# First full version of the DLRM tower kernel: embedding gathers, pairwise kernel-product interaction with a hi/lo float32r split, and the three-layer top MLP, in raw Bass with hand-written semaphores

A Trainium2 kernel in raw Bass, reviewed for correctness before it was run.

## The reference

~~~python
import numpy as np
import jax
import jax.numpy as jnp
def _softmax(x, axis=-1):
    return jax.nn.softmax(x, axis=axis)
def _gelu(x):
    return jax.nn.gelu(x, approximate=True)
def _silu(x):
    return jax.nn.silu(x)
def _sigmoid(x):
    return jax.nn.sigmoid(x)
def _layernorm(x, axis=-1, eps=1e-05):
    m = jnp.mean(x, axis=axis, keepdims=True)
    v = jnp.var(x, axis=axis, keepdims=True)
    return (x - m) / jnp.sqrt(v + eps)
def _scatter_add(tgt, idx, src, axis=0):
    return tgt.at[idx].add(src)
def _segment_sum(src, seg, n):
    return jax.ops.segment_sum(src, seg, n)
kernel_name = 'mk_dlrm_tower_d1_rec_r8_4aaaaa'
def setup_inputs(seed: int=0):
    np.random.seed(seed)
    _w = jnp.asarray
    def _rec_inputs():
        import jax
        import jax.numpy as jnp
        _tk = jax.random.key(seed)
        dense_ctx = jax.random.normal(jax.random.fold_in(_tk, 190), (512, 16), jnp.float32)
        ids = jnp.stack([jax.random.randint(jax.random.fold_in(_tk, 200 + f), (512,), 0, v, jnp.int32) for f, v in enumerate([1000, 1250, 125000, 1000, 1000, 125000, 125000, 1250, 12500, 1250, 1000, 1000, 12500, 12500, 1000, 12500, 1250, 12500, 1000, 1000, 1000, 1250, 1250, 1250, 12500, 1000, 1250, 12500, 1250, 1000, 1000, 1250])], axis=1)
        tbl_0 = 0.05 * jax.random.normal(jax.random.fold_in(_tk, 500 + 0), (1000, 64), jnp.float32)
        tbl_1 = 0.05 * jax.random.normal(jax.random.fold_in(_tk, 500 + 1), (1250, 64), jnp.float32)
        tbl_2 = 0.05 * jax.random.normal(jax.random.fold_in(_tk, 500 + 2), (125000, 64), jnp.float32)
        tbl_3 = 0.05 * jax.random.normal(jax.random.fold_in(_tk, 500 + 3), (1000, 64), jnp.float32)
        tbl_4 = 0.05 * jax.random.normal(jax.random.fold_in(_tk, 500 + 4), (1000, 64), jnp.float32)
        tbl_5 = 0.05 * jax.random.normal(jax.random.fold_in(_tk, 500 + 5), (125000, 64), jnp.float32)
        tbl_6 = 0.05 * jax.random.normal(jax.random.fold_in(_tk, 500 + 6), (125000, 64), jnp.float32)
        tbl_7 = 0.05 * jax.random.normal(jax.random.fold_in(_tk, 500 + 7), (1250, 64), jnp.float32)
        tbl_8 = 0.05 * jax.random.normal(jax.random.fold_in(_tk, 500 + 8), (12500, 64), jnp.float32)
        tbl_9 = 0.05 * jax.random.normal(jax.random.fold_in(_tk, 500 + 9), (1250, 64), jnp.float32)
        tbl_10 = 0.05 * jax.random.normal(jax.random.fold_in(_tk, 500 + 10), (1000, 64), jnp.float32)
        tbl_11 = 0.05 * jax.random.normal(jax.random.fold_in(_tk, 500 + 11), (1000, 64), jnp.float32)
        tbl_12 = 0.05 * jax.random.normal(jax.random.fold_in(_tk, 500 + 12), (12500, 64), jnp.float32)
        tbl_13 = 0.05 * jax.random.normal(jax.random.fold_in(_tk, 500 + 13), (12500, 64), jnp.float32)
        tbl_14 = 0.05 * jax.random.normal(jax.random.fold_in(_tk, 500 + 14), (1000, 64), jnp.float32)
        tbl_15 = 0.05 * jax.random.normal(jax.random.fold_in(_tk, 500 + 15), (12500, 64), jnp.float32)
        tbl_16 = 0.05 * jax.random.normal(jax.random.fold_in(_tk, 500 + 16), (1250, 64), jnp.float32)
        tbl_17 = 0.05 * jax.random.normal(jax.random.fold_in(_tk, 500 + 17), (12500, 64), jnp.float32)
        tbl_18 = 0.05 * jax.random.normal(jax.random.fold_in(_tk, 500 + 18), (1000, 64), jnp.float32)
        tbl_19 = 0.05 * jax.random.normal(jax.random.fold_in(_tk, 500 + 19), (1000, 64), jnp.float32)
        tbl_20 = 0.05 * jax.random.normal(jax.random.fold_in(_tk, 500 + 20), (1000, 64), jnp.float32)
        tbl_21 = 0.05 * jax.random.normal(jax.random.fold_in(_tk, 500 + 21), (1250, 64), jnp.float32)
        tbl_22 = 0.05 * jax.random.normal(jax.random.fold_in(_tk, 500 + 22), (1250, 64), jnp.float32)
        tbl_23 = 0.05 * jax.random.normal(jax.random.fold_in(_tk, 500 + 23), (1250, 64), jnp.float32)
        tbl_24 = 0.05 * jax.random.normal(jax.random.fold_in(_tk, 500 + 24), (12500, 64), jnp.float32)
        tbl_25 = 0.05 * jax.random.normal(jax.random.fold_in(_tk, 500 + 25), (1000, 64), jnp.float32)
        tbl_26 = 0.05 * jax.random.normal(jax.random.fold_in(_tk, 500 + 26), (1250, 64), jnp.float32)
        tbl_27 = 0.05 * jax.random.normal(jax.random.fold_in(_tk, 500 + 27), (12500, 64), jnp.float32)
        tbl_28 = 0.05 * jax.random.normal(jax.random.fold_in(_tk, 500 + 28), (1250, 64), jnp.float32)
        tbl_29 = 0.05 * jax.random.normal(jax.random.fold_in(_tk, 500 + 29), (1000, 64), jnp.float32)
        tbl_30 = 0.05 * jax.random.normal(jax.random.fold_in(_tk, 500 + 30), (1000, 64), jnp.float32)
        tbl_31 = 0.05 * jax.random.normal(jax.random.fold_in(_tk, 500 + 31), (1250, 64), jnp.float32)
        _rk = jax.random.fold_in(_tk, 7)
        W_top1 = 0.0441942 * jax.random.normal(jax.random.fold_in(_tk, 801), (512, 512), jnp.float32)
        W_top2 = 0.0441942 * jax.random.normal(jax.random.fold_in(_tk, 802), (512, 256), jnp.float32)
        W_top3 = 0.0625 * jax.random.normal(jax.random.fold_in(_tk, 803), (256, 1), jnp.float32)
        b_top1 = jnp.zeros((512,), jnp.float32)
        b_top2 = jnp.zeros((256,), jnp.float32)
        return (dense_ctx, ids, tbl_0, tbl_1, tbl_2, tbl_3, tbl_4, tbl_5, tbl_6, tbl_7, tbl_8, tbl_9, tbl_10, tbl_11, tbl_12, tbl_13, tbl_14, tbl_15, tbl_16, tbl_17, tbl_18, tbl_19, tbl_20, tbl_21, tbl_22, tbl_23, tbl_24, tbl_25, tbl_26, tbl_27, tbl_28, tbl_29, tbl_30, tbl_31, W_top1, b_top1, W_top2, b_top2, W_top3)
    dense_ctx, ids, tbl_0, tbl_1, tbl_2, tbl_3, tbl_4, tbl_5, tbl_6, tbl_7, tbl_8, tbl_9, tbl_10, tbl_11, tbl_12, tbl_13, tbl_14, tbl_15, tbl_16, tbl_17, tbl_18, tbl_19, tbl_20, tbl_21, tbl_22, tbl_23, tbl_24, tbl_25, tbl_26, tbl_27, tbl_28, tbl_29, tbl_30, tbl_31, W_top1, b_top1, W_top2, b_top2, W_top3 = _rec_inputs()
    def _L0_rec_setup():
        import jax, jax.numpy as jnp
        import numpy as np
        B, F, E = (512, 32, 64)
        P = F * (F - 1) // 2
        key = jax.random.key(seed)
        k1, k2 = jax.random.split(key)
        x = jax.random.normal(k1, (B, F, E), dtype=jnp.float32)
        kernel = jax.random.normal(k2, (E, P, E), dtype=jnp.float32) * 0.05
        return {'x': x, 'kernel': kernel}
    _L0_rec_all = _L0_rec_setup()
    _L0_rec_in = {k: v for k, v in _L0_rec_all.items() if k in ('kernel',)}
    del _L0_rec_all
    return {'dense_ctx': dense_ctx, 'ids': ids, 'tbl_0': tbl_0, 'tbl_1': tbl_1, 'tbl_2': tbl_2, 'tbl_3': tbl_3, 'tbl_4': tbl_4, 'tbl_5': tbl_5, 'tbl_6': tbl_6, 'tbl_7': tbl_7, 'tbl_8': tbl_8, 'tbl_9': tbl_9, 'tbl_10': tbl_10, 'tbl_11': tbl_11, 'tbl_12': tbl_12, 'tbl_13': tbl_13, 'tbl_14': tbl_14, 'tbl_15': tbl_15, 'tbl_16': tbl_16, 'tbl_17': tbl_17, 'tbl_18': tbl_18, 'tbl_19': tbl_19, 'tbl_20': tbl_20, 'tbl_21': tbl_21, 'tbl_22': tbl_22, 'tbl_23': tbl_23, 'tbl_24': tbl_24, 'tbl_25': tbl_25, 'tbl_26': tbl_26, 'tbl_27': tbl_27, 'tbl_28': tbl_28, 'tbl_29': tbl_29, 'tbl_30': tbl_30, 'tbl_31': tbl_31, 'W_top1': W_top1, 'b_top1': b_top1, 'W_top2': W_top2, 'b_top2': b_top2, 'W_top3': W_top3, 'L0_rec_kernel': _L0_rec_in['kernel']}
def reference(dense_ctx, ids, tbl_0, tbl_1, tbl_2, tbl_3, tbl_4, tbl_5, tbl_6, tbl_7, tbl_8, tbl_9, tbl_10, tbl_11, tbl_12, tbl_13, tbl_14, tbl_15, tbl_16, tbl_17, tbl_18, tbl_19, tbl_20, tbl_21, tbl_22, tbl_23, tbl_24, tbl_25, tbl_26, tbl_27, tbl_28, tbl_29, tbl_30, tbl_31, W_top1, b_top1, W_top2, b_top2, W_top3, L0_rec_kernel):
    import jax
    import jax.numpy as jnp
    def _L0_rec_ref(x, kernel):
        import jax, jax.numpy as jnp
        import numpy as np
        B, F, E = (512, 32, 64)
        P = F * (F - 1) // 2
        nf = x.shape[1]
        row_idx, col_idx = np.triu_indices(nf, k=1)
        p = x[:, row_idx, :]
        q = x[:, col_idx, :]
        kp = jnp.einsum('bpe,fpe,bpf->bp', p, kernel, q)
        return kp
    e = jnp.stack([tbl_0[ids[:, 0]], tbl_1[ids[:, 1]], tbl_2[ids[:, 2]], tbl_3[ids[:, 3]], tbl_4[ids[:, 4]], tbl_5[ids[:, 5]], tbl_6[ids[:, 6]], tbl_7[ids[:, 7]], tbl_8[ids[:, 8]], tbl_9[ids[:, 9]], tbl_10[ids[:, 10]], tbl_11[ids[:, 11]], tbl_12[ids[:, 12]], tbl_13[ids[:, 13]], tbl_14[ids[:, 14]], tbl_15[ids[:, 15]], tbl_16[ids[:, 16]], tbl_17[ids[:, 17]], tbl_18[ids[:, 18]], tbl_19[ids[:, 19]], tbl_20[ids[:, 20]], tbl_21[ids[:, 21]], tbl_22[ids[:, 22]], tbl_23[ids[:, 23]], tbl_24[ids[:, 24]], tbl_25[ids[:, 25]], tbl_26[ids[:, 26]], tbl_27[ids[:, 27]], tbl_28[ids[:, 28]], tbl_29[ids[:, 29]], tbl_30[ids[:, 30]], tbl_31[ids[:, 31]]], axis=1)
    z = _L0_rec_ref(e, L0_rec_kernel)
    z = z.reshape(z.shape[0], -1)
    h = jnp.concatenate([z, dense_ctx], axis=1)
    h = jnp.maximum(h @ W_top1 + b_top1, 0.0)
    h = jnp.maximum(h @ W_top2 + b_top2, 0.0)
    y = h @ W_top3
    return y
_drawn_inputs = setup_inputs
def setup_inputs(seed=0):
    import zlib
    import numpy as np
    out = dict(_drawn_inputs(seed))
    spreads = {'b_top1': (0.0, 0.1), 'b_top2': (0.0, 0.1)}
    factors = {'tbl_0': 6.37,
     'tbl_1': 6.31,
     'tbl_2': 5.505,
     'tbl_3': 5.902,
     'tbl_4': 4.687,
     'tbl_5': 6.459,
     'tbl_6': 5.924,
     'tbl_7': 4.968,
     'tbl_8': 5.727,
     'tbl_9': 5.947,
     'tbl_10': 5.967,
     'tbl_11': 5.584,
     'tbl_12': 5.427,
     'tbl_13': 5.474,
     'tbl_14': 5.997,
     'tbl_15': 5.775,
     'tbl_16': 5.206,
     'tbl_17': 6.178,
     'tbl_18': 5.108,
     'tbl_19': 5.574,
     'tbl_20': 5.434,
     'tbl_21': 5.707,
     'tbl_22': 6.203,
     'tbl_23': 6.355,
     'tbl_24': 6.065,
     'tbl_25': 5.671,
     'tbl_26': 5.757,
     'tbl_27': 5.57,
     'tbl_28': 5.836,
     'tbl_29': 5.726,
     'tbl_30': 5.491,
     'tbl_31': 6.456}
    for name, (base, spread) in spreads.items():
        noise = np.random.default_rng([zlib.crc32(name.encode()), seed]).standard_normal(out[name].shape)
        drawn = base * np.exp(spread * noise) if base else spread * noise
        out[name] = jnp.asarray(drawn.astype(out[name].dtype))
    for name, factor in factors.items():
        out[name] = (out[name] * factor).astype(out[name].dtype)
    return out
~~~

## The kernel

A first version; none has passed the check yet.

The kernel gathers 32 embedding fields, turns them to embedding-major layout on TensorE, and computes all 496 pairwise bilinear interactions as 256 stationary tiles that each hold up to two pairs sharing one left field. To keep fp32 accuracy at float32r speed, embeddings and pair weights are split into high and low parts, with an embedding's two parts stacked over the 128 partitions. VectorE multiplies each product by the right-hand fields, selector matmuls reduce over the embedding into z rows, and a placement matmul puts the dense features into the unused rows. The first layer's weight rows are permuted to match, and the MLP runs from SBUF at the end, reusing the interaction's PSUM banks.

~~~python
from contextlib import ExitStack
import concourse.bass as bass
import numpy as np
from concourse import mybir
F32 = mybir.dt.float32
F32R = mybir.dt.float32r
I32 = mybir.dt.int32
U32 = mybir.dt.uint32
ALU = mybir.AluOpType
ACT = mybir.ActivationFunctionType
P = 128
BATCH, FIELDS, EMB, DENSE = 512, 32, 64, 16
N1, N2 = 512, 256
BT = BATCH // P
BLOCKS = FIELDS // 2
TILES = [(i, m) for m in range(BLOCKS) for i in range(2 * m + 1)]
STEPS = len(TILES) // 2
GROUP = 64
GROUPS = len(TILES) // GROUP
CHUNK = 8
CHUNKS = len(TILES) // CHUNK
CW = CHUNK * P
CS = CHUNK // 2
NT = 3
NW = 4
NG = 3
NR = 3
NK = 5
SEL = 62
C_EYE, C_SEL, C_PLACE = 0, P, P + SEL
C_ALL = C_PLACE + GROUPS * P
def pair_index(i, j):
    return i * (FIELDS - 1) - i * (i - 1) // 2 + (j - i - 1)
def z_row(tile, half):
    g, t = divmod(tile, GROUP)
    return g, 32 * (t % 4) + 2 * (t // 4) + half
def block_steps(m):
    return m * m // 2
def tower_kernel(nc, dense_t, ids, tables, w1, b1, w2, b2, w3, pairs, consts, out):
    turn_ahead = lambda m: 0 if m < 7 else 5
    lo_ahead = lambda m: 0 if m < 7 else 4
    turn_at = {}
    x_lo_at = {}
    for m in range(BLOCKS):
        turn_at.setdefault(block_steps(m) - turn_ahead(m), []).append(m)
        x_lo_at.setdefault(block_steps(m) - lo_ahead(m), []).append(m)
    k_lo_at = {}
    k_hi_at = {}
    for c in range(CHUNKS):
        k_lo_at.setdefault(max(0, CS * (c - NK + 2)), []).append(c)
        k_hi_at.setdefault(max(0, CS * (c - NK + 2) - 2), []).append(c)
    with ExitStack() as ctx:
        def sb(name, shape, dt=F32):
            return ctx.enter_context(nc.sbuf_tensor(name, shape, dt))
        def psum(name, shape):
            return ctx.enter_context(nc.psum_tensor(name, shape, F32))
        def sem(name):
            return ctx.enter_context(nc.semaphore(name))
        cst = sb("cst", [P, C_ALL])
        eye = cst[:, C_EYE:C_EYE + P]
        ids_sb = sb("ids_sb", [P, BT, FIELDS], I32)
        dense_sb = sb("dense_sb", [DENSE, BATCH])
        gathered = sb("gathered", [P, NG, BT, 2 * EMB])
        xt = sb("xt", [P, BLOCKS, BATCH])
        xs = sb("xs", [P, FIELDS, BATCH], F32R)
        k_raw = sb("k_raw", [P, NR, CW])
        k_hi = sb("k_hi", [P, NK, CW], F32R)
        k_lo = sb("k_lo", [P, NK, CW], F32R)
        weighted = sb("weighted", [P, NW, 2, BATCH])
        z_sb = sb("z_sb", [P, GROUPS, BATCH])
        w1_sb = sb("w1_sb", [P, GROUPS, N1])
        w2_sb = sb("w2_sb", [P, N1 // P, N2])
        w3_sb = sb("w3_sb", [P, N2 // P])
        b1_sb = sb("b1_sb", [P, N1 // P])
        b2_sb = sb("b2_sb", [P, N2 // P])
        h1 = xt[:, 0:N1 // P, :]
        h2 = xt[:, N1 // P:N1 // P + N2 // P, :]
        y_sb = xt[0:1, N1 // P + N2 // P, :]
        product = psum("product", [P, NT, 2, BATCH])
        z_ps = psum("z_ps", [P, BATCH])
        turned = psum("turned", [P, BATCH])
        ids_in = sem("ids_in")
        cst_in = sem("cst_in")
        dense_in = sem("dense_in")
        weights_in = sem("weights_in")
        raw_in = [sem(f"raw_in{r}") for r in range(NR)]
        block_in = [sem(f"block_in{g}") for g in range(NG)]
        block_turned = sem("block_turned")
        block_hi = sem("block_hi")
        block_lo = sem("block_lo")
        chunk_hi = sem("chunk_hi")
        chunk_lo = sem("chunk_lo")
        products_done = sem("products_done")
        weighted_done = sem("weighted_done")
        sums_done = sem("sums_done")
        z_copied = sem("z_copied")
        h1_done = sem("h1_done")
        h1_ready = sem("h1_ready")
        h2_done = sem("h2_done")
        h2_ready = sem("h2_ready")
        y_done = sem("y_done")
        y_ready = sem("y_ready")
        y_out = sem("y_out")
        def weighting_in1(s):
            m0, m1 = TILES[2 * s][1], TILES[2 * s + 1][1]
            if m0 == m1:
                return xt[:, m0:m0 + 1, :].to_broadcast([P, 2, BATCH])
            return xt[:, m0:m0 + 2, :]
        with nc.Block() as block:
            @block.sync
            def _(sp):
                sp.dma_start(ids_sb[:, :, :], ids.rearrange("(t p) f -> p t f", p=P)).then_inc(ids_in, 16)
                for c in range(CHUNKS):
                    if c >= NR:
                        sp.wait_ge(chunk_lo, c - NR + 1)
                    for half in range(2):
                        sp.dma_start(k_raw[64 * half:64 * half + 64, c % NR, :],
                                     pairs[:, c * CW:(c + 1) * CW]).then_inc(raw_in[c % NR], 16)
                    if c == 0:
                        sp.dma_start(cst[:, :], consts).then_inc(cst_in, 16)
                        sp.dma_start(dense_sb[:, :], dense_t).then_inc(dense_in, 16)
                    if c == NK:
                        sp.dma_start(w1_sb[:, :, :], w1.rearrange("(g p) n -> p g n", p=P)).then_inc(weights_in, 16)
                        sp.dma_start(w2_sb[:, :, :], w2.rearrange("(g p) n -> p g n", p=P)).then_inc(weights_in, 16)
                        sp.dma_start(w3_sb[:, :], w3).then_inc(weights_in, 16)
                        sp.dma_start(b1_sb[:, :], b1).then_inc(weights_in, 16)
                        sp.dma_start(b2_sb[:, :], b2).then_inc(weights_in, 16)
                sp.wait_ge(y_ready, 1)
                sp.dma_start(out, y_sb).then_inc(y_out, 16)
                sp.wait_ge(y_out, 16)
            @block.gpsimd
            def _(pool):
                pool.wait_ge(ids_in, 16)
                for m in range(BLOCKS):
                    if m >= NG:
                        pool.wait_ge(block_turned, m - NG + 1)
                    for field in (2 * m, 2 * m + 1):
                        for t in range(BT):
                            pool.indirect_dma_start(
                                gathered[:, m % NG, t, (field % 2) * EMB:(field % 2 + 1) * EMB], None,
                                tables[field],
                                bass.IndirectOffsetOnAxis(ap=ids_sb[:, t, field:field + 1].bitcast(U32), axis=0),
                            ).then_inc(block_in[m % NG], 16)
            @block.tensor
            def _(pe):
                def turn_block(m):
                    pe.wait_ge(block_in[m % NG], 2 * BT * 16 * (m // NG + 1))
                    if m >= 1:
                        pe.wait_ge(block_hi, m)
                        pe.wait_ge(block_lo, m)
                    for t in range(BT):
                        mm = pe.transpose(turned[:, t * P:(t + 1) * P], gathered[:, m % NG, t, :], eye)
                    mm.then_inc(block_turned, 1)
                def products(s):
                    if s % CS == 0:
                        pe.wait_ge(chunk_hi, s // CS + 1)
                        pe.wait_ge(chunk_lo, s // CS + 1)
                    if s >= NT:
                        pe.wait_ge(weighted_done, s - NT + 1)
                    for y in range(2):
                        t = 2 * s + y
                        i, m = TILES[t]
                        if i == 0:
                            pe.wait_ge(block_hi, m + 1)
                            pe.wait_ge(block_lo, m + 1)
                        col = slice((t % CHUNK) * P, (t % CHUNK + 1) * P)
                        slot = (t // CHUNK) % NK
                        pe.matmul(product[:, s % NT, y, :], k_hi[:, slot, col], xs[:, i, :],
                                  start=True, stop=False)
                        mm = pe.matmul(product[:, s % NT, y, :], k_lo[:, slot, col], xs[:, i, :],
                                       start=False, stop=True)
                    mm.then_inc(products_done, 1)
                def sums(q):
                    g, at = divmod(q, GROUP // 4)
                    if at == 0:
                        if g >= 1:
                            pe.wait_ge(z_copied, g)
                        else:
                            pe.wait_ge(dense_in, 16)
                        pe.matmul(z_ps[:, :], cst[0:DENSE, C_PLACE + g * P:C_PLACE + (g + 1) * P],
                                  dense_sb[:, :], start=True, stop=False, skip_group_check=True)
                    pe.wait_ge(weighted_done, 2 * q + 2)
                    for c in range(4):
                        mm = pe.matmul(z_ps[32 * c:32 * c + 32, :],
                                       cst[:, C_SEL + 30 - 2 * at:C_SEL + 62 - 2 * at],
                                       weighted[:, (2 * q + c // 2) % NW, c % 2, :],
                                       start=False, stop=(at == GROUP // 4 - 1), skip_group_check=True)
                    mm.then_inc(sums_done, 1)
                pe.wait_ge(cst_in, 16)
                for s in range(STEPS):
                    for m in turn_at.get(s, ()):
                        turn_block(m)
                    products(s)
                    if s % 2 == 1 and s >= 3:
                        sums((s - 3) // 2)
                sums(STEPS // 2 - 1)
                pe.wait_ge(weights_in, 5 * 16)
                pe.wait_ge(weighted_done, STEPS)
                layer_ps = [product[:, n // 2, n % 2, :] for n in range(2 * NT)]
                pe.wait_ge(z_copied, GROUPS)
                for n in range(N1 // P):
                    for g in range(GROUPS):
                        mm = pe.matmul(layer_ps[n], w1_sb[:, g, n * P:(n + 1) * P], z_sb[:, g, :],
                                       start=(g == 0), stop=(g == GROUPS - 1))
                    mm.then_inc(h1_done, 1)
                for n in range(N2 // P):
                    for g in range(N1 // P):
                        if n == 0:
                            pe.wait_ge(h1_ready, g + 1)
                        mm = pe.matmul(layer_ps[4 + n], w2_sb[:, g, n * P:(n + 1) * P], h1[:, g, :],
                                       start=(g == 0), stop=(g == N1 // P - 1))
                    mm.then_inc(h2_done, 1)
                for g in range(N2 // P):
                    pe.wait_ge(h2_ready, g + 1)
                    mm = pe.matmul(layer_ps[0][0:1, :], w3_sb[:, g:g + 1], h2[:, g, :],
                                   start=(g == 0), stop=(g == N2 // P - 1))
                mm.then_inc(y_done, 1)
            @block.scalar
            def _(act):
                def block_hi_parts(m):
                    act.wait_ge(block_turned, m + 1)
                    act.activation(xs[0:64, 2 * m, :], turned[0:64, :], ACT.Copy)
                    act.activation(xs[64:128, 2 * m + 1, :], turned[64:128, :], ACT.Copy)
                    act.activation(xt[:, m, :], turned[:, :], ACT.Copy).then_inc(block_hi, 1)
                def chunk_hi_part(c):
                    act.wait_ge(raw_in[c % NR], 32 * (c // NR + 1))
                    if c >= NK:
                        act.wait_ge(products_done, CS * (c - NK + 1))
                    act.activation(k_hi[:, c % NK, :], k_raw[:, c % NR, :], ACT.Copy).then_inc(chunk_hi, 1)
                def copy_z(g):
                    act.wait_ge(sums_done, (g + 1) * GROUP // 4)
                    act.activation(z_sb[:, g, :], z_ps[:, :], ACT.Copy).then_inc(z_copied, 1)
                for s in range(STEPS):
                    for c in k_hi_at.get(s, ()):
                        chunk_hi_part(c)
                    for m in turn_at.get(s, ()):
                        block_hi_parts(m)
                    if s % (GROUP // 2) == 4 and s > 4:
                        copy_z(s // (GROUP // 2) - 1)
                copy_z(GROUPS - 1)
                act.wait_ge(weights_in, 5 * 16)
                for n in range(N1 // P):
                    act.wait_ge(h1_done, n + 1)
                    act.activation(h1[:, n, :], product[:, n // 2, n % 2, :], ACT.Relu,
                                   bias=b1_sb[:, n:n + 1]).then_inc(h1_ready, 1)
                for n in range(N2 // P):
                    act.wait_ge(h2_done, n + 1)
                    act.activation(h2[:, n, :], product[:, 2, n, :], ACT.Relu,
                                   bias=b2_sb[:, n:n + 1]).then_inc(h2_ready, 1)
                act.wait_ge(y_done, 1)
                act.activation(y_sb, product[0:1, 0, 0, :], ACT.Copy).then_inc(y_ready, 1)
            @block.vector
            def _(dve):
                def block_lo_parts(m):
                    dve.wait_ge(block_hi, m + 1)
                    dve.tensor_tensor(xs[64:128, 2 * m, :], turned[0:64, :],
                                      xs[0:64, 2 * m, :].bitcast(F32), ALU.subtract)
                    dve.tensor_tensor(xs[0:64, 2 * m + 1, :], turned[64:128, :],
                                      xs[64:128, 2 * m + 1, :].bitcast(F32), ALU.subtract).then_inc(block_lo, 1)
                def chunk_lo_part(c):
                    dve.wait_ge(chunk_hi, c + 1)
                    dve.tensor_tensor(k_lo[:, c % NK, :], k_raw[:, c % NR, :],
                                      k_hi[:, c % NK, :].bitcast(F32), ALU.subtract).then_inc(chunk_lo, 1)
                def weighting(s):
                    dve.wait_ge(products_done, s + 1)
                    if s >= NW:
                        dve.wait_ge(sums_done, (s - NW) // 2 + 1)
                    dve.tensor_tensor(weighted[:, s % NW, :, :], product[:, s % NT, :, :],
                                      weighting_in1(s), ALU.mult).then_inc(weighted_done, 1)
                for s in range(STEPS):
                    for c in k_lo_at.get(s, ()):
                        chunk_lo_part(c)
                    for m in x_lo_at.get(s, ()):
                        block_lo_parts(m)
                    weighting(s)
def _constants():
    c = np.zeros((P, C_ALL), np.float32)
    c[:, C_EYE:C_EYE + P] = np.eye(P, dtype=np.float32)
    c[0:64, C_SEL + 30] = 1
    c[64:128, C_SEL + 31] = 1
    for t, (i, m) in enumerate(TILES):
        if i == 2 * m:
            g, row = z_row(t, 0)
            c[m, C_PLACE + g * P + row] = 1
    return c
def _layout(inputs):
    kernel_in = np.asarray(inputs["L0_rec_kernel"])
    w1_in = np.asarray(inputs["W_top1"])
    n_pairs = kernel_in.shape[1]
    pair_of = np.full(2 * len(TILES), -1)
    w1_row = np.zeros(GROUPS * P, int)
    for t, (i, m) in enumerate(TILES):
        for half in range(2):
            g, row = z_row(t, half)
            if 2 * m + half > i:
                pair_of[2 * t + half] = pair_index(i, 2 * m + half)
                w1_row[g * P + row] = pair_of[2 * t + half]
            else:
                w1_row[g * P + row] = n_pairs + m
    pairs = np.zeros((EMB, 2 * len(TILES), EMB), kernel_in.dtype)
    pairs[:, pair_of >= 0] = kernel_in[:, pair_of[pair_of >= 0]]
    arrays = {
        "dense_t": np.asarray(inputs["dense_ctx"]).T,
        "ids": np.asarray(inputs["ids"]),
        "w1": w1_in[w1_row],
        "b1": np.asarray(inputs["b_top1"]).reshape(N1 // P, P).T,
        "w2": np.asarray(inputs["W_top2"]),
        "b2": np.asarray(inputs["b_top2"]).reshape(N2 // P, P).T,
        "w3": np.asarray(inputs["W_top3"]).reshape(N2 // P, P).T,
        "pairs": pairs.reshape(EMB, -1),
        "consts": _constants(),
    }
    for f in range(FIELDS):
        arrays[f"tbl_{f}"] = np.asarray(inputs[f"tbl_{f}"])
    return {name: np.ascontiguousarray(a) for name, a in arrays.items()}
def kernel(**inputs):
    import concourse.bacc as bacc
    from concourse.bass_utils import run_bass_kernel_spmd
    nc = bacc.Bacc("TRN2", target_bir_lowering=False, num_devices=1)
    arrays = _layout(inputs)
    dram = {
        name: nc.dram_tensor(name, a.shape, mybir.dt.from_np(a.dtype), kind="ExternalInput").ap()
        for name, a in arrays.items()
    }
    out = nc.dram_tensor("out", (BATCH, 1), F32, kind="ExternalOutput").ap()
    tower_kernel(
        nc, dram["dense_t"], dram["ids"], [dram[f"tbl_{f}"] for f in range(FIELDS)], dram["w1"],
        dram["b1"], dram["w2"], dram["b2"], dram["w3"], dram["pairs"], dram["consts"],
        out.rearrange("b o -> o b"),
    )
    r = run_bass_kernel_spmd(nc, [arrays], core_ids=[0])
    return r.results[0]["out"]
~~~

## The check

The check is the build for the chip, then a run in the instruction-level simulator with its race detector on. The run must end, and the outputs must be finite and agree with the reference within bounds. The ways it can end:

A. it passes
B. a data race: two accesses to the same memory (SBUF, PSUM or DRAM) that nothing orders, a PSUM bank conflict among them
C. a semaphore race: a wait that different increments can meet, or an increment or clear that is not ordered with a wait and can change what the wait sees
D. deadlock or hang: instructions wait on each other for ever, whether the build finds the cycle, the simulator stops, or the run times out
E. NaN or inf turns up in an output or on the way
F. wrong values: finite, but they differ from the reference by more than the check allows
G. a read of memory that was never written or still holds another tile's data, or an access out of bounds
H. the build refuses the kernel: no space, an operand or instruction that the hardware rules do not allow, or a check of the builder such as low-precision accumulation
I. the chip stops the program with an error

## The review, before the run

**Capacity.** The SBUF tensors sum to about 199,960 bytes per partition. That is under the roughly 208 KiB the Trainium skill's SBUF page gives as usable on trn2. PSUM is 6 + 1 + 1 = 8 banks.

**`k_raw`.** Sync waits `chunk_lo >= c - 2`, so DVE has finished chunk c-3. DVE itself waited on `chunk_hi`, so ACT has finished too. Two DMAs of 16 match `32 * (c // NR + 1)`. Safe.

**`k_hi`/`k_lo`.** `products_done >= 4(c-4)` is exactly the end of chunk c-5, the slot's previous user. DVE inherits this order through `chunk_hi`. Safe.

**`gathered`.** Eight DMAs of 16 match `2 * BT * 16 * (m // NG + 1)`. Refill waits on `block_turned >= m - 2`. Safe.

**`turned`.** PE waits for both `block_hi` and `block_lo`, and DVE reads only after ACT. No bank conflict.

**`product`.** PE waits `weighted_done >= s - 2` and DVE waits `products_done >= s + 1`. Safe.

**`weighted`.** Step s waits `sums_done >= (s-4)//2 + 1`, which covers the reader of step s-4. Safe.

**`z_ps`.** One full-width `start=True` matmul per group clears and sets all quadrants, then the 32-column matmuls accumulate. ACT reads after 16 sums, and PE waits on `z_copied`. Safe.

**Deadlock.** At step 0, ACT and DVE handle chunks 0–3 first. Chunk 3's load needs only `chunk_lo >= 1`. Turn 1 then waits for hi 0 and lo 0, both of which proceed.
- At steps 35, 67 and 99, PE waits for `z_copied`. ACT reaches the copy at 36, 68 and 100.
- ACT's turns of blocks 9 and 12, at steps 35 and 67, are fed by PE turns issued before those sums.
- No cycle found.

**Tail.** `h1`, `h2` and `y_sb` overlay `xt` only after `weighted_done >= 128`. Banks 0–3, 4–5 and then 0 are separated by `h1_ready` and `h2_ready`.

**Selectors and rows.** Tile 4q+c, half h lands in row 32c + 2·at + h, which agrees with `z_row`. The 16 rows with `i == 2 * m` take dense feature m through `C_PLACE`, and `w1_row` matches. `pair_index` is triu order.

**Hi/lo split.** Both partition halves of `k_raw` hold the same weights, so `k_hi` and `k_lo` each multiply x_hi + x_lo. Sound.

**Least trusted: the axis order of the pair weights.** The reference is `einsum('bpe,fpe,bpf->bp', p, kernel, q)`, with p the row field i and q the column field j > i. Kernel axis 0 (f) therefore contracts with x_j, and axis 2 (e) with x_i.

`_layout` copies without a transpose: `pairs[:, pair_of >= 0] = kernel_in[:, pair_of[pair_of >= 0]]`, then `pairs.reshape(EMB, -1)`. So f lies on the partitions and e on the stationary columns.

A matmul is lhsT.T @ rhs, and rhs is `xs[:, i, :]`. The partition index f is therefore summed against x_i. The output partitions (half, e) are then multiplied by `xt[:, m]`, which is x_j.

The kernel computes Σ K[f,p,e]·x_i[f]·x_j[e]. The reference needs Σ K[f,p,e]·x_i[e]·x_j[f]. Each 64×64 matrix is used transposed. The weights are independent normals, so the matrices are not symmetric.

Size of the error: the embedding scale is about 0.05·5.7 ≈ 0.285, so z has a standard deviation near 64·0.05·0.285² ≈ 0.26. Over 496 rows with weights of 0.044 this gives about 0.26 per h1 pre-activation, against about 0.18 from the dense features. Nearly independent z values would shift y far outside rounding error. No later step undoes the swap.

**Residual doubts.** The builder might object to the 32-column output at partition 96, or to DVE writing partitions 64–127 from inputs at 0–63. The TensorE page lists column position 96 as valid, and each DVE subtract in `block_lo_parts` has only one SBUF input.

A 4%, B 4%, C 1%, D 2%, E 1%, F 82%, G 1%, H 4%, I 1%

Forecast: F

## The result

The version gave wrong values.

~~~text
output 0 (512, 1): relative error 1.024e+00 (under 2e-2 is asked for); farthest at (234, 0): -0.15998589992523193 for 0.2505474388599396
~~~

## The repair

A later version passed the same check. Against the failing version:

~~~diff
--- before.py
+++ after.py
@@ -29,7 +29,8 @@
 SEL = 62
 C_EYE, C_SEL, C_PLACE = 0, P, P + SEL
 C_ALL = C_PLACE + GROUPS * P
-def pair_index(i, j):
+def pair_index(a, b):
+    i, j = FIELDS - 1 - b, FIELDS - 1 - a
     return i * (FIELDS - 1) - i * (i - 1) // 2 + (j - i - 1)
 def z_row(tile, half):
     g, t = divmod(tile, GROUP)
@@ -134,10 +135,11 @@
                 for m in range(BLOCKS):
                     if m >= NG:
                         pool.wait_ge(block_turned, m - NG + 1)
-                    for field in (2 * m, 2 * m + 1):
+                    for number in (2 * m, 2 * m + 1):
+                        field = FIELDS - 1 - number
                         for t in range(BT):
                             pool.indirect_dma_start(
-                                gathered[:, m % NG, t, (field % 2) * EMB:(field % 2 + 1) * EMB], None,
+                                gathered[:, m % NG, t, (number % 2) * EMB:(number % 2 + 1) * EMB], None,
                                 tables[field],
                                 bass.IndirectOffsetOnAxis(ap=ids_sb[:, t, field:field + 1].bitcast(U32), axis=0),
                             ).then_inc(block_in[m % NG], 16)
~~~

## Which parts matter

Each of these was run through the same check:

- only the part of the repair at lines 32 to 32 (from `def pair_index(i, j):`) of the failing version: gave wrong values, as before
- only the part of the repair at lines 137 to 140 (from `for field in (2 * m, 2 * m + 1):`) of the failing version: gave wrong values, as before

## Why

**The fault.** The pair weights meet the two fields of a pair in exchanged roles. The reference computes `jnp.einsum('bpe,fpe,bpf->bp', p, kernel, q)`. Here p is the lower-numbered field (`row_idx`) and q the higher-numbered one (`col_idx`). Axis 2 of the kernel array, e, belongs to the lower field, and axis 0, f, to the higher.

`_layout` keeps those axes as they come: `pairs[:, pair_of >= 0] = kernel_in[:, pair_of[pair_of >= 0]]`, then `pairs.reshape(EMB, -1)`. So f runs over the partitions of `k_raw`, and e over the stationary columns. The Trainium skill's page "TensorE: Matmul & The Clock Gate" gives a matmul as lhsT.T @ rhs, so the partition index is the one summed.

The moving operand is `xs[:, i, :]`, the lower field, because `_layout` fills only halves with `2 * m + half > i`. VectorE then multiplies by `weighting_in1(s)`, the higher field, and the selector matmuls sum over e.

Take tile 0, half 1: i = 0, partner 1, `pair_index(0, 1)` = 0.
- The failing version forms Σ K[f,0,e]·x0[f]·x1[e].
- The reference wants Σ K[f,0,e]·x0[e]·x1[f].

The same exchange holds for all 496 pairs. The 64×64 matrices are independent random draws, so they are not symmetric; the two sums share only the terms with f = e, 64 of 4096, and the z values are nearly unrelated to the right ones. Every number stays finite. The check reports `relative error 1.024e+00` against an allowed 2e-2, far outside anything rounding would give.

**The repair.** It numbers the fields in reverse, and leaves the axis order in `_layout` and the matmuls alone. `field = FIELDS - 1 - number` puts field 31 − n into place n. The operand in place i is now the higher field of the pair, and its partner, with a larger place, the lower. `pair_index` maps places (a, b) back to fields (31 − b, 31 − a).

For the same tile, place 0 holds field 31 and place 1 field 30. The new `pair_index(0, 1)` is 30·31 − 435 + 0 = 495. The kernel then forms Σ K[f,495,e]·x31[f]·x30[e], which is the reference term with p = x30 and q = x31. `w1_row` is filled from `pair_of`, so the first-layer rows move with it. The dense rows use `n_pairs + m` and do not depend on field order. This cures the arithmetic.

**Which parts count.** Each part alone gave wrong values, so both are needed.
- `pair_index` alone gives fields 0 and 1 the matrix and W1 row of pair 495.
- The gather alone gives fields 31 and 30 those of pair 0.
- In the gather-only version just the 16 pairs with a + b = 31 come out right.

Within the gather part, `(number % 2)` also matters by the code. The reversed field has the opposite parity to its place, so keeping `field % 2` would swap the halves of each block. That line was not run apart.

A smaller repair would exchange axes 0 and 2 of `kernel_in` in `_layout`, since both have length 64. This was not run.

**What is left open.** The failing message gives one error norm and one worst element, so it does not itself name the transposition. That rests on the algebra and on the repaired version passing with synchronisation and matmuls unchanged.

## On a chip

The fault would do the same harm on a chip: the operands hold the wrong arrangement of weights, so the fault would give finite wrong numbers and raise no error of its own. This rests on the code and on the Trainium skill's definition of a matmul; no chip run is shown.

## The review in hindsight

The review was right in letter and in cause. The step that decided it was to write both contractions with index names: "The kernel computes Σ K[f,p,e]·x_i[f]·x_j[e]. The reference needs Σ K[f,p,e]·x_i[e]·x_j[f]." It also asked whether the matrices could be symmetric, and whether the resulting change in z would shift y beyond rounding error, before calling the exchange fatal.

Its synchronisation findings are borne out as far as the simulator goes. The repaired version keeps every wait and increment, and passed with the race detector on. The two residual doubts, a 32-column output at partition 96 and the subtracts that cross partition halves, are likewise in the version that passed.

The review proposed no repair. It did locate the error in the pairing of kernel axes with operands, which is the pairing the repair turns round through the field order.

## What to carry to other kernels

Where a bilinear form is split into a matmul and an elementwise product, write the reference's index letters beside the axes: which letter lies on the partitions, which on the stationary columns, and which field meets each. Equal axis lengths, 64 and 64 here, let a transposed weight pass every shape check, and random weights leave no symmetry to hide it. When a repair renumbers items, every lookup keyed by the old number must be brought into line with it; here either half alone still gave wrong values.
